# A change to a kernel

A Trainium2 kernel in raw Bass. Each change is traced through the code before it is run; then its result is given, and at the end why.

## The inputs

From the reference program:

~~~python
kernel_name = 'mk_seq_postln_d2_jaxref_r8_54e96c'
~~~

The reference program's inputs, by name, type and shape:

~~~text
L0_attn_x: float32 [2, 512, 512]
L0_attn_Wq_down: float32 [512, 64]
L0_attn_Wq_up: float32 [64, 512]
L0_attn_Wq_rope: float32 [512, 8192]
L0_attn_Wkv_down: float32 [512, 64]
L0_attn_Wk_up: float32 [64, 512]
L0_attn_Wv_up: float32 [64, 512]
L0_attn_Wk_rope: float32 [512, 64]
L0_attn_Wo: float32 [512, 512]
L0_ffn_w1: float32 [1376, 512]
L0_ffn_w3: float32 [1376, 512]
L0_ffn_w2: float32 [512, 1376]
L0_ffn_lora_A1: float32 [16, 512]
L0_ffn_lora_B1: float32 [1376, 16]
L0_ffn_lora_A3: float32 [16, 512]
L0_ffn_lora_B3: float32 [1376, 16]
L0_ffn_lora_A2: float32 [16, 1376]
L0_ffn_lora_B2: float32 [512, 16]
L1_attn_Wq: float32 [512, 4096]
L1_attn_Wk: float32 [512, 1024]
L1_attn_Wv: float32 [512, 1024]
L1_attn_Wo: float32 [4096, 512]
L1_ffn_weight: float32 [512, 512]
L1_ffn_bias: float32 [512]
L1_ffn_centroids: float32 [64, 512]
L1_ffn_assignments: int32 [512]
~~~

## The kernel

This version passes the check below. Parts that the changes do not touch are left out, as marked.

~~~python
import math
from contextlib import ExitStack
import concourse.bass as bass
from concourse import mybir
F32 = mybir.dt.float32
F32R = mybir.dt.float32r
ACT = mybir.ActivationFunctionType
ALU = mybir.AluOpType
AXX = mybir.AxisListType.X
P = 128
T = 1024
NB = 2
S = T // NB
# ... lines 14 to 20 left out
ROPE = 64
# ... lines 22 to 25 left out
MROW = 96
KC0 = ROPE + HD0
# ... lines 28 to 32 left out
def mla_stage(nc, ctx, dram, sb, groups=NG):
    SCALE = float((HD0 + ROPE) ** -0.5)
    own = ExitStack()
    with own:
# ... lines 37 to 44 left out
        Q2 = sb["Q2"]
        K1 = sb["K1"]
        K2 = sb["K2"]
# ... lines 48 to 64 left out
        w_step = sem("wq_step")
        w_split = sem("wq_split")
# ... lines 67 to 97 left out
        zeros_set = sem("zeros_set")
# ... lines 99 to 148 left out
        def _(sp):
# ... lines 150 to 152 left out
            def rows(tile, src, g, b, row, parts, landed):
                at = ROPE + row * HD0
# ... lines 155 to 159 left out
            def content(g, b):
                rows(Q2, "content_q", g, b, 0, 1, max_in[b])
                rows(Q2, "content_q", g, b, 1, 2, content_in[b])
                rows(K2, "content_k", g, b, 0, 2, content_in[b])
                rows(K2, "content_k", g, b, 2, 1, content_in[b])
            def copy_q(n, b):
                sp.wait_ge(q_high, 2 * n + 2)
                sp.dma_start(Q1[0:ROPE, b, :, :].bitcast(F32), Q2[0:ROPE, b, :, :].bitcast(F32)).then_inc(q_copied[b], 16)
# ... lines 168 to 184 left out
            sp.wait_ge(zeros_set, 4)
# ... lines 186 to 194 left out
            def body(g, first, last):
                for b in range(NB):
                    n = 2 * g + b
                    sp.wait_ge(row_made, n + 1)
                    sp.dma_start(Q2[MROW:MROW + 1, b, :, :].bitcast(F32), mrow[0:GH, :].bitcast(F32)).then_inc(row_in, 16)
                    if not last:
                        max_keys(g + 1, b)
                    if b == 0 and not last:
                        sp.wait_ge(w_split, 2 * g + 2)
                        sp.sem_inc(gate_sp, 1)
                        load_w(g + 1)
                    if not (last and b == 1):
                        copy_q(n + 1, 1 - b)
                    if not last:
                        sp.wait_ge(scored, 8 * (n + 1))
                        sp.sem_inc(gate_sp, 1)
                        content(g + 1, b)
                    if last and b == 1:
                        sp.wait_ge(v_in, 2 * n)
                        sp.dma_start(V[:, 0:DC, :], dram["wo0"].rearrange("(c p) n -> p c n", p=P)).then_inc(sb["wo0_in"], 16)
            run(sp, body)
        @block.gpsimd
        def _(pool):
            def split_w(g, pair):
                if pair == 0:
                    pool.wait_ge(w_in, 16 * (g + 1))
                pool.wait_ge(w_split, 2 * g + pair)
                pool.wait_ge(q_made, 4 * g - 1 + pair)
                pool.sem_inc(gate_pool, 1)
                pool.tensor_copy(w_hi[:, :, pair, :], w_raw[:, :, pair, :]).then_inc(w_step, 1)
                pool.wait_ge(w_step, 2 * g + pair + 1)
                pool.tensor_tensor(w_lo[:, :, pair, :], w_raw[:, :, pair, :], w_hi[:, :, pair, :],
                                   ALU.subtract).then_inc(w_split, 1)
            def values(g, b, n, first):
                if not first:
                    pool.wait_ge(pv_made, n - 1)
                    pool.sem_inc(gate_pool, 1)
                def heads(t, count):
                    return V[:, b * ST + t:b * ST + t + count, bass.ds(g * GH * HD0, GH * HD0)].rearrange(
                        "p t (h d) -> p t h d", h=GH)
                def part(slot, k):
                    return slot[:, b, :, :, 0:VP * HD0].rearrange("p t h (d k) -> p t h d k", k=VP)[:, :, :, :, k]
                pool.tensor_copy(part(V_slot, 0), heads(PAIRED, ST - PAIRED)).then_inc(v_in, 1)
                pool.tensor_copy(part(V_parts, 0), heads(0, PAIRED)).then_inc(v_step, 1)
                pool.wait_ge(v_step, 4 * n + 1)
                pool.sem_inc(gate_pool, 1)
                pool.tensor_tensor(v_rest[:, :, :, :], heads(0, PAIRED), part(V_parts, 0), ALU.subtract).then_inc(v_step, 1)
                pool.wait_ge(v_step, 4 * n + 2)
                pool.sem_inc(gate_pool, 1)
                pool.tensor_copy(part(V_parts, 1), v_rest[:, :, :, :]).then_inc(v_step, 1)
                pool.wait_ge(v_step, 4 * n + 3)
                pool.sem_inc(gate_pool, 1)
                pool.tensor_tensor(v_rest[:, :, :, :], v_rest[:, :, :, :], part(V_parts, 1), ALU.subtract).then_inc(v_step, 1)
                pool.wait_ge(v_step, 4 * n + 4)
                pool.sem_inc(gate_pool, 1)
                pool.tensor_copy(part(V_parts, 2), v_rest[:, :, :, :]).then_inc(v_in, 1)
            def low_p(n, j):
                pool.wait_ge(p_high, GH * n + j + 1)
                pool.sem_inc(gate_pool, 1)
                pool.tensor_tensor(p_lo[:, j, :, :], probs[:, j, 0:PAIRED, :], p_hi[:, j, :, :], ALU.subtract)\
                    .then_inc(p_low, 1)
            def body(g, first, last):
                for b in range(NB):
                    n = 2 * g + b
                    if b == 0 and not last:
                        split_w(g + 1, 0)
                    if first and b == 0:
                        pool.wait_ge(job_high, len(jobs))
                        pool.sem_inc(gate_pool, 1)
                    low_p(n, 0)
                    if b == 0 and not last:
                        split_w(g + 1, 1)
                    values(g, b, n, first)
                    for j in range(1, GH):
                        low_p(n, j)
            for slot in (V_slot, V_parts):
                pool.memset(slot[:, :, :, :, :], 0.0).then_inc(set_up, 1)
            pool.wait_ge(set_up, 2)
            for slot in (V_slot, V_parts):
                pool.memset(slot[:, :, :, :, VP * HD0:VP * HD0 + 1], 1.0).then_inc(set_up, 1)
            pool.memset(ident[:, :], 0.0).then_inc(set_up, 1)
            pool.wait_ge(set_up, 5)
# ... lines 277 to 282 stand in the diff
                                   ALU.subtract).then_inc(w_split, 1)
            for b in range(NB):
                pool.wait_ge(rope_low, b + 1)
                pool.tensor_copy(K2[0:ROPE, b, 1:GH, :], K2[0:ROPE, b, 0:1, :].broadcast_to([ROPE, GH - 1, S]))\
                    .then_inc(rope_spread, 1)
            run(pool, body)
        @block.scalar
        def _(act):
            def high(n, b, pair, src=ps_x):
                act.wait_ge(q_made, 2 * n + pair + 1)
                for k in range(2):
                    ins = act.activation(Q2[0:ROPE, b, 2 * pair + k, :], src[k * ROPE:(k + 1) * ROPE, :], ACT.Copy)
                ins.then_inc(q_high, 1)
            def exp(n, j, half):
                act.wait_ge(scored, 8 * n + 2 * j + half + 1)
                act.activation(probs[:, j, 2 * half:2 * half + 2, :], ps_score[half][:, :, :], ACT.Exp,
                               scale=SCALE).then_inc(exped, 1)
            def high_p(n, j):
                act.wait_ge(exped, 8 * n + 2 * j + 1)
                act.activation(p_hi[:, j, :, :], probs[:, j, 0:PAIRED, :], ACT.Copy).then_inc(p_high, 1)
            def take_o(n):
                act.wait_ge(pv_made, n + 1)
                act.activation(oT[:, :], ps_o[:, :], ACT.Copy).then_inc(o_taken, 1)
            def job(n):
                kind, m, b = jobs[n]
                act.wait_ge(job_made, n + 1)
                if kind == "c":
                    out = cT[:, b * S:(b + 1) * S]
                elif kind == "r":
                    out = K1[:, b, :]
                elif kind == "v":
                    out = V[:, m, :]
                else:
                    out = hi[kind][:, m, b * S:(b + 1) * S]
                act.activation(out, bank(n), ACT.Copy).then_inc(job_high, 1)
                if kind == "r":
                    act.wait_ge(job_high, n + 1)
                    for j in range(GH):
                        act.activation(KX[0:ROPE, b, j, :], K1[0:ROPE, b, :], ACT.Copy).then_inc(rope_set, 1)
            for n in range(N_R // 2):
                job(n)
            act.wait_ge(w_in, 16)
            for pair in range(2):
                act.activation(w_hi[:, :, pair, :], w_raw[:, :, pair, :], ACT.Copy).then_inc(w_step, 1)
            for n in range(N_R // 2, N_R + 1):
                job(n)
            high(0, 0, 0)
            high(0, 0, 1, ps_o)
            job(N_R + 1)
            job(N_V)
            for m in range(DC):
                act.wait_ge(parts_out[m], 64)
            def body(g, first, last):
                for b in range(NB):
                    n = 2 * g + b
                    more = not (last and b == 1)
                    before = not (first and b == 0)
                    for kind, at in ACT_ORDER:
                        if kind == "A" and more:
                            high(n + 1, 1 - b, 0)
                        if kind == "A" and not before:
                            for t in range(1, TT):
                                if t == 6:
                                    act.wait_ge(job_made, len(jobs))
                                job(N_V + t)
                        if kind == "w":
                            act.wait_ge(max_turned, n + 1)
                            if before:
                                act.wait_ge(row_in, 16 * n)
                            act.activation(mrow[0:GH, :], ps_max[0][0:GH, :], ACT.Copy, scale=-1.0,
                                           bias=EXP_SHIFT / SCALE).then_inc(row_made, 1)
                        if kind == "t" and before:
                            take_o(n - 1)
                        if kind == "x":
                            exp(n, at[0], at[1])
                        if kind == "h":
                            high_p(n, at[0])
                        if kind == "B" and more:
                            high(n + 1, 1 - b, 1)
            run(act, body)
            take_o(2 * groups - 1)
        @block.vector
        def _(dve):
            def low(n, b, pair, src=ps_x):
                dve.wait_ge(q_high, 2 * n + pair + 1)
                for k in range(2):
                    ins = dve.tensor_tensor(Q1[ROPE:P, b, 2 * pair + k, :], src[k * ROPE:(k + 1) * ROPE, :],
                                            Q2[0:ROPE, b, 2 * pair + k, :], ALU.subtract)
                ins.then_inc(q_low, 1)
            def take_max(n, j, t):
                dve.wait_ge(max_made, 16 * n + 4 * j + t + 1)
                dve.tensor_reduce(row_max[:, t, j:j + 1], ps_max[t % 2][:, :], axis=AXX, op=ALU.max)\
                   .then_inc(max_taken, 1)
            def normalise(g, b, n):
                dve.wait_ge(o_turned, n + 1)
                outs = ps_x[:, :].rearrange("p (u m) -> p u m", u=ST * GH)
                dve.reciprocal(recip[:, :, :, :].rearrange("p t h a -> p (t h) a"), outs[:, :, VP * HD0:VP * HD0 + 1])\
                   .then_inc(r_made, 1)
                dve.tensor_reduce(o_sum[:, :, :, :].rearrange("p t h d -> p (t h) d"),
                                  outs[:, :, 0:VP * HD0].rearrange("p u (d k) -> p u d k", k=VP), axis=AXX, op=ALU.add)\
                   .then_inc(r_made, 1)
                dve.wait_ge(r_made, 2 * n + 2)
                dve.tensor_tensor(O[:, b * ST:(b + 1) * ST, bass.ds(g * GH * HD0, GH * HD0)].rearrange(
                    "p t (h d) -> p t h d", h=GH), o_sum[:, :, :, :],
                    recip[:, :, :, :].broadcast_to([P, ST, GH, HD0]), ALU.mult).then_inc(o_made, 1)
            def rope_keys(b):
                n = N_R + b
# ... lines 390 to 401 stand in the diff
                dve.wait_ge(x_split, 2 * c + 1)
                dve.tensor_tensor(sb["xl"][:, c, :], xT[:, c, :], sb["xh"][:, c, :], ALU.subtract).then_inc(x_split, 1)
            for n in range(NB, N_R):
                kind, m, b = jobs[n]
                dve.wait_ge(job_high, n + 1)
                dve.tensor_tensor(lo[kind][:, m, b * S:(b + 1) * S], bank(n), hi[kind][:, m, b * S:(b + 1) * S],
                                  ALU.subtract).then_inc(job_low, 1)
            rope_keys(0)
            for pair in range(2):
                dve.wait_ge(parts_out[pair], 64)
                low(0, 0, pair, (ps_x, ps_o)[pair])
                for j in range(2 * pair, 2 * pair + 2):
                    for t in range(ST):
                        take_max(0, j, t)
            rope_keys(1)
            for m in range(2, DC):
                dve.wait_ge(parts_out[m], 64)
            def body(g, first, last):
                for b in range(NB):
                    n = 2 * g + b
                    more = not (last and b == 1)
                    for kind, at in DVE_ORDER:
                        if kind == "a" and more:
                            low(n + 1, 1 - b, 0)
                        if kind == "m" and more:
                            take_max(n + 1, at[0], at[1])
                        if kind == "b" and more:
                            low(n + 1, 1 - b, 1)
                        if kind == "o" and not (first and b == 0):
                            normalise(g - 1 + b, 1 - b, n - 1)
            run(dve, body)
            normalise(groups - 1, 1, 2 * groups - 1)
            dve.wait_ge(o_made, 2 * groups)
        @block.tensor
        def _(pe):
            def queries(g, b, pair, third, out=ps_x):
                if b == 0 and third == 0:
                    pe.wait_ge(w_split, 2 * g + pair + 1)
                w, x = ((w_hi, "xh"), (w_lo, "xh"), (w_hi, "xl"))[third]
                for c in range(DC):
                    last = pe.matmul(out[:, :], w[:, c, pair, :], sb[x][:, c, b * S:(b + 1) * S],
                                     start=third == c == 0, stop=third == 2 and c == DC - 1)
                if third == 2:
                    last.then_inc(q_made, 1)
            def max_scores(g, b, n, j, t, wait_free=True):
                if j % 2 == 0 and t == 0:
                    pe.wait_ge(q_high, 2 * n + j // 2 + 1)
                if j == 0 and t == 0:
                    pe.wait_ge(max_in[b], 32 * (g + 1))
                    if wait_free:
                        pe.wait_ge(row_made, n)
                if wait_free:
                    pe.wait_ge(max_taken, 16 * n + 4 * j + t - 1)
                pe.matmul(ps_max[t % 2][:, :], Q2[0:KC0, b, j, t * P:(t + 1) * P], KX[0:KC0, b, j, :],
                          start=True, stop=True).then_inc(max_made, 1)
            def scores(g, n, b, j, half, wait_free=True):
                if j == half == 0:
                    pe.wait_ge(q_low, 2 * n + 2)
                    pe.wait_ge(q_copied[b], 16 * (g + 1))
                    pe.wait_ge(row_in, 16 * (n + 1))
                    pe.wait_ge(content_in[b], 48 * (g + 1))
                if wait_free:
                    pe.wait_ge(exped, 8 * n + 2 * j + half - 1)
                for k in range(2):
                    t = 2 * half + k
                    pe.matmul(ps_score[half][:, k, :], K1[:, b, t * P:(t + 1) * P], Q1[:, b, j, :],
                              start=True, stop=False)
                    last = pe.matmul(ps_score[half][:, k, :], K2[0:MROW + 1, b, j, t * P:(t + 1) * P],
                                     Q2[0:MROW + 1, b, j, :], start=False, stop=True)
                last.then_inc(scored, 1)
            def outputs(n, b, t):
                if t == V_FIRST:
                    pe.wait_ge(exped, 8 * (n + 1))
                    pe.wait_ge(v_in, 2 * n + 2)
                if t >= PAIRED:
                    for j in range(GH):
                        pe.matmul(ps_o[32 * j:32 * (j + 1), :], V_slot[:, b, t - PAIRED, j, :], probs[:, j, t, :],
                                  start=t == V_FIRST, stop=False)
                    return
                if t == FIRST_PAIRED:
# ... lines 482 to 728 left out
def swiglu_stage(nc, ctx, dram, sb, mem):
    own = ExitStack()
    with own:
# ... lines 732 to 777 left out
        for s in ("eps_set", "mean_var", "rooted", "inverse", "normed", "x_turned", "high", "low"):
            sb["norm_" + s] = ctx.enter_context(nc.semaphore("norm_" + s))
# ... lines 780 to 1109 left out
        wq_split = sem("wq_split")
# ... lines 1111 to 1730 left out
def program(nc, dram, out):
    for name in ("content_q", "content_k"):
        dram[name] = nc.dram_tensor(name, (NH0, PARTS * HD0, T), F32, kind="Internal").ap()
    with ExitStack() as ctx:
        def keep(stack, name, shape, dt=F32):
            sb[name] = stack.enter_context(nc.sbuf_tensor(name, shape, dt))
        sb = {name: ctx.enter_context(nc.semaphore(name)) for name in ("gate_sp", "gate_pool", "gate_dve")}
# ... lines 1738 to 1744 left out
        sb["wo0_in"] = ctx.enter_context(nc.semaphore("wo0_in"))
        with ExitStack() as layer:
            for name in ("Q1", "Q2", "K2", "KX"):
# ... lines 1748 to 1819 left out
~~~

## The check

Each version is built for the chip and then run in the instruction-level simulator with its race detector on. The run must end, and the outputs must be finite and agree with the reference within bounds. A version can fail by a data race, a semaphore race, a deadlock, NaN or inf, wrong values, a read of memory that it has not written, or a refusal by the build. The simulator fills memory that was never written with NaN and refuses most reads of bytes that still belong to an earlier tile. The race detector takes semaphore waits and drains, with what follows from them, as order. Queue order serves between TensorE's matmuls and transposes, except in the row-tile case below; on another engine it does not order a compute instruction's write after an earlier compute instruction's read, whatever the distance. It also counts as data races, when nothing orders them, two engines on one PSUM bank and 32-partition quadrant, reads included; two matmuls from different row tiles of one tiling mode into one bank and quadrant; and two Pool instructions in which different Q7 cores both read or both write the same 16 partitions, the cores being counted from each operand's start partition. A wait on an engine's compute instruction covers its earlier compute instructions. Most reads of SBUF or PSUM bytes last written under another tensor's name are refused, padding included.

## Change 1, to the kernel above

~~~diff
--- before.py
+++ after.py
@@ -277,6 +277,13 @@
             pool.affine_select(out=ident[:, :], in_=ident[:, :], compare_op=ALU.not_equal, fill=1.0,
                                base=0, pattern=[[-1, P]], channel_multiplier=1).then_inc(set_up, 1)
             pool.wait_ge(set_up, 6)
+            for b in range(NB):
+                for tile in (Q2, K2):
+                    pool.memset(tile[ROPE:P, b, :, :].bitcast(F32), 0.0).then_inc(zeros_set, 1)
+            pool.wait_ge(zeros_set, 2 * NB)
+            for b in range(NB):
+                pool.memset(K2[MROW:MROW + 1, b, :, :].bitcast(F32), 1.0).then_inc(zeros_set, 1)
+                pool.wait_ge(zeros_set, 2 * NB + b + 1)
             for pair in range(2):
                 pool.wait_ge(w_step, pair + 1)
                 pool.tensor_tensor(w_lo[:, :, pair, :], w_raw[:, :, pair, :], w_hi[:, :, pair, :],
@@ -390,12 +397,6 @@
                 dve.wait_ge(job_high, n + 1)
                 dve.tensor_tensor(K2[0:ROPE, b, 0, :], bank(n)[0:ROPE, :], K1[0:ROPE, b, :], ALU.subtract)\
                    .then_inc(rope_low, 1)
-            for b in range(NB):
-                for tile in (Q2, K2):
-                    dve.memset(tile[ROPE:P, b, :, :].bitcast(F32), 0.0).then_inc(zeros_set, 1)
-            dve.wait_ge(zeros_set, 2 * NB)
-            for b in range(NB):
-                dve.memset(K2[MROW:MROW + 1, b, :, :].bitcast(F32), 1.0).then_inc(zeros_set, 1)
             for c in range(DC):
                 dve.wait_ge(x_in[c], 16)
                 dve.tensor_copy(sb["xh"][:, c, :], xT[:, c, :]).then_inc(x_split, 1)
~~~

### Trace

1. Hunk 1 (Pool prologue, after `pool.wait_ge(set_up, 6)`): adds four zero memsets on partitions 64–127 of Q2 and K2 for b=0,1, each incrementing `zeros_set`. It then adds a wait for 4, and two memsets of K2 partition 96 to 1.0, with waits for 5 and 6. Hunk 2 (DVE prologue): removes the same six memsets and the DVE wait for 4. No shape, pool size or PSUM bank changes.

2. Counts. Pool: Q2 b0, K2 b0, Q2 b1, K2 b1 bring `zeros_set` to 4. The wait for `2 * NB` = 4 passes. Ones b0 gives 5 and the wait for 5 passes; ones b1 gives 6 and the wait for 6 passes. No other increment of `zeros_set` is printed, so a single engine raises it. SP's `sp.wait_ge(zeros_set, 4)` can be met only by the four zero memsets, because the fifth increment comes after Pool's own wait for 4. No semaphore race shows here.

3. Can Pool hang? The lines before the new block wait only for `set_up` 2, 5 and 6, all raised by Pool: two slot memsets, then two ones memsets and the ident memset, then the affine_select. Nothing in the new block needs SP, ACT, PE or DVE. After it, Pool waits for `w_step` from ACT, as it did before. SP's wait for 4 therefore leads back to Pool work without outside inputs, and there is no cycle.

4. Do different Q7 cores meet on one group of 16 partitions? By the check, cores are counted from the start partition. A memset starting at 64 gives partition 96 to its third core (core 2). The one-row memset starting at 96 gives it to core 0. The Trainium skill (GPSIMD engine) states that consecutive Pool instructions are no barrier between the cores and asks for a semaphore wait where one reads partitions that a different core wrote in the preceding one. `pool.wait_ge(zeros_set, 2 * NB)` supplies a wait between these two writes.

5. The neighbours on Pool: in front, affine_select on `ident` starts at 0 and is waited for by `set_up` 6, which also covers the earlier memsets. The four zero memsets share one start, hence one core mapping. The two ones memsets share start 96. Behind them, the `w_lo` subtract uses the plain mapping, where 96–111 is core 6; ones b1 would clash with it, but the wait for 6 separates them. The later K2[0:ROPE] spread writes partitions 0–63 and comes after that wait as well.

6. Do SP's writes come after the zeros? `content` fills rows from ROPE up, and the `mrow` copy writes Q2 partition 96. Both stand after SP's wait for 4 in queue order, so the zeros are complete first. MROW = 96 is the ones row in K2; content has three row blocks from 64 (parts 0–2), which must end at or below 96. The value of HD0 is on a line left out, but neither side of that layout changes. Content and ones may overlap in time on different partitions.

7. Does PE read the ones row before it is written? `scores` reads `K2[0:MROW + 1, b, j, ...]` and has no wait on `zeros_set`. Formerly DVE's `q_low` covered the DVE memsets; that cover is gone. The replacement: `scores` waits for `q_low` 2 at n=0, which follows `q_made` and thus `queries(0, 0, ...)`. There `pe.wait_ge(w_split, 2 * g + pair + 1)` waits for Pool's first `w_lo` subtracts. Those issue after Pool waited for `zeros_set` 6, so both ones rows are in place. The prologue calls are left out, but the printed `queries` makes the wait at b=0, third=0, and its third=1 reads `w_lo`. At n=1 and n=15-style later trips the order already holds on PE's queue.

8. Does any other reader or writer lose order? ACT's `high` writes Q2 partitions 0–63 and DVE's rope subtract writes K2 0–63: disjoint from 64–127. `max_scores` reads Q2[0:KC0], whose content rows come through `max_in`, raised by SP DMAs after the zeros. On DVE the removed self-wait sat before the first `x_in` copy; the following subtract keeps `x_split`, and `q_low` keeps its own waits.

9. Legality: memset on GpSimd into SBUF is listed as a common Pool operation; the operands are SBUF, viewed as F32, starting at 64 with 64 partitions and at 96 with one. No PSUM is touched, and tensor names stay the same.

10. Weighing: the riskiest new access is the ones row of K2 read by `scores`, closed by `w_split` in `queries` after Pool's wait for 6. The core clash is closed by the waits for 4 and 6. No fault stands; the forecast is a pass.

Verdict before the run: it passes the check (chance of passing: 90 in 100).

### Result

The version passed the check. It also gave the right result on a Trainium2 chip.

## Why change 1 passed

A near version failed with a data race:

~~~text
RaceCondition: Serialization hazard (Pool instruction with Q7 core 0 writing SBUF partitions 96-111 then Pool instruction with Q7 core 6 writing SBUF partitions 96-111): the earlier instruction is Pool instruction #17 and engine Pool is only synchronized with Pool instructions through #15 when the current instruction issues; two Q7 cores both reading, or both writing, the same 16 SBUF partitions at the same time can corrupt data and hang the Pool engine (seen on trn2 hardware). Make the Pool engine wait for the earlier instruction's completion before it issues the current one.
Earlier instruction:
[cut]
~~~

From that version to this one:

~~~diff
--- before.py
+++ after.py
@@ -284,4 +284,5 @@
             for b in range(NB):
                 pool.memset(K2[MROW:MROW + 1, b, :, :].bitcast(F32), 1.0).then_inc(zeros_set, 1)
+                pool.wait_ge(zeros_set, 2 * NB + b + 1)
             for pair in range(2):
                 pool.wait_ge(w_step, pair + 1)
~~~

The move puts the memsets of partitions 64–127 of Q2 and K2 on Pool, whose Q7 cores are counted from the operand's start partition. The ones memsets `K2[MROW:MROW + 1, b, :, :]` start at 96, so core 0 serves that row. The next Pool compute instruction, the `w_lo` subtract, is not sliced by partition and is counted from start 0, so core 6 serves 96–111.

The near version differs only by lacking `pool.wait_ge(zeros_set, 2 * NB + b + 1)`. Its message names core 0 writing 96–111, then core 6 writing 96–111, with Pool synchronized only through #15 when #17 is the earlier instruction. In the printed Pool code only the ones memsets put core 0 on 96–111, and the next Pool writer counted from start 0 is the `w_lo` subtract. The printed message is cut before the instructions, so only the choice of the b=1 memset over the b=0 one is likely rather than shown. `pool.wait_ge(w_step, pair + 1)` waits on ACT and orders neither. The bytes differ, so the deciding rule, from the check and the message, concerns cores and partitions.

With the line, Pool waits for 5 and then 6 before the subtract. `pool.wait_ge(zeros_set, 2 * NB)` likewise separates core 2 of the zero memsets from core 0. In the kernel before the change these memsets were DVE's, so no Q7 core took part. PE's read of the ones row is ordered through `w_split`, which Pool raises after these waits.

The trace in hindsight. The forecast was right, and for the real cause. Step 5 decided it: "ones b1 would clash with it, but the wait for 6 separates them" agrees with the near version's message, which names core 0 and then core 6 writing 96–111. Step 4 rightly found core 2 against core 0 at partition 96. The counts 4, 5 and 6 recompute. 

Step 6 relies on the order of SP's prologue, partly left out, and on HD0. Step 7 relies on left-out calls of `queries` and `scores`, and its "n=15-style" trip is a guess, since the group count is not printed. The pass settles those doubts for the simulator, and the chip run gave the right result.

To carry over. When memsets of a partition slice move to Pool, count the Q7 cores from each operand's start partition and, where a later Pool instruction has a different core write the same 16 partitions, check that a Pool wait that covers the memset, or a drain, comes between them, even if the tensors differ.
